# A change to a kernel

A Trainium2 kernel in raw Bass. Each change is traced through the code before it is run; then its result is given, and at the end why.

## The inputs

From the reference program:

~~~python
kernel_name = 'mk_xattn_ffn_d2_seqx_r8_f5d6c7'
~~~

The reference program's inputs, by name, type and shape:

~~~text
x: float32 [16, 100, 256]
ctx_512: float32 [16, 1444, 64]
L0_xattn_Wq: float32 [2048, 256]
L0_xattn_w_kc_q: float32 [16, 128, 192]
L0_xattn_w_kc_kv: float32 [16, 128, 64]
L0_xattn_W_qr: float32 [16, 192, 64]
L0_xattn_W_kr: float32 [16, 64, 64]
L0_xattn_Wo: float32 [256, 2048]
L0_ffn_router_w: float32 [8, 256]
L0_ffn_Wg: float32 [8, 688, 256]
L0_ffn_Wu: float32 [8, 688, 256]
L0_ffn_Wd: float32 [8, 256, 688]
L1_xattn_Wq: float32 [256, 256]
L1_xattn_Wkv_expand: float32 [512, 64]
L1_xattn_Wout: float32 [256, 256]
L1_ffn_gate_w: float32 [16, 256]
L1_ffn_w1: float32 [16, 256, 176]
L1_ffn_w2: float32 [16, 176, 256]
L1_ffn_sw1: float32 [1, 256, 176]
L1_ffn_sw2: float32 [1, 176, 256]
~~~

## The kernel

This version passes the check below. Parts that the changes do not touch are left out, as marked.

~~~python
from contextlib import ExitStack
import concourse.bass as bass
from concourse import mybir
ALU = mybir.AluOpType
ACT = mybir.ActivationFunctionType
F32 = mybir.dt.float32
F32R = mybir.dt.float32r
BF16 = mybir.dt.bfloat16
U32 = mybir.dt.uint32
AX = mybir.AxisListType
P = 128
B, S, D = 16, 100, 256
SK, DC = 1444, 64
H = 16
K0, DQ, R0 = 128, 192, 64
KD = D // P
CB = 4
CH = CB * S
NC = B // CB
HALF = DQ // 2
KT = -(-SK // P)
SKP = KT * P
# ... lines 23 to 30 left out
class Core:
    def __init__(self, nc, ctx):
        self.nc, self.ctx = nc, ctx
        self.banks = ctx.enter_context(nc.psum_tensor("banks", [P, 8, PSUM_COLS], F32))
        self.psum = [self.banks[:, i, :] for i in range(8)]
        self.stats = fixed(ctx, nc, "stats", [S, B, 6])
        self.sems = []
    def batch_stats(self, X, b):
        return self.nc.vector.bn_stats(self.stats[:, b, :], X[:, b, :])
    def sem(self, name):
        self.sems.append(self.nc.alloc_semaphore(name=name))
        return self.sems[-1]
# ... lines 43 to 45 left out
        self.sems = []
def fixed(ctx, nc, name, shape, dtype=F32):
# ... lines 48 to 55 stand in the diff
        dve = core.sem(tag + "dve")
        var_ready = core.sem(tag + "var")
        std_ready = core.sem(tag + "std")
        xn_ready = core.sem(tag + "xn")
        turned = core.sem(tag + "turned")
        hi_ready = core.sem(tag + "hi")
        with nc.Block() as block:
            @block.sync
            def _(sp):
                if loads:
                    loads(sp)
# ... lines 67 to 72 stand in the diff
                step = B - known
                def chained(ins):
                    nonlocal step
                    step += 1
                    ins.then_inc(dve, 1)
# ... lines 78 to 85 left out
                nc.vector.scalar_tensor_tensor(var, diff, 0.25, sq, ALU.mult, ALU.add).then_inc(var_ready, 1)
# ... lines 87 to 89 left out
                chained(nc.vector.tensor_tensor(y2, rstd, rstd, ALU.mult))
                chained(nc.vector.tensor_tensor(y2, y2, var, ALU.mult))
# ... lines 92 to 98 stand in the diff
                    v.wait_ge(hi_ready, n + 1)
                    hi = XH[:, k, c * CH:(c + 1) * CH]
                    nc.vector.tensor_tensor(XL[:, k, c * CH:(c + 1) * CH], psum[n][:, 0:CH], as_f32(hi), ALU.subtract)
            @block.scalar
            def _(act):
# ... lines 104 to 107 left out
                for n in range(NC * KD):
                    c, k = divmod(n, KD)
                    act.wait_ge(turned, n + 1)
                    nc.scalar.activation(XH[:, k, c * CH:(c + 1) * CH], psum[n][:, 0:CH], ACT.Copy).then_inc(hi_ready, 1)
            @block.tensor
# ... lines 113 to 124 stand in the diff
    for lh, ll, rh, rl in parts:
        todo += [(lh, rh), (lh, rl), (ll, rh)]
    for n, (lhs, rhs) in enumerate(todo):
# ... lines 128 to 142 stand in the diff
    def load(self, sp):
        dram = self.dram
        sp.dma_start(self.wq[:], dram["Wq"].rearrange("(h k) d -> k h d", k=K0)).then_inc(self.in_q, 16)
        sp.dma_start(self.wkq[:], dram["w_kc_q"].rearrange("h k q -> k h q")).then_inc(self.in_q, 16)
        sp.dma_start(self.wqr[:], dram["W_qrT"]).then_inc(self.in_r, 16)
        sp.dma_start(self.wkr[:], dram["W_krT"]).then_inc(self.in_r, 16)
        sp.dma_start(self.wo[:], dram["WoT"].rearrange("(h k) d -> k h d", k=K0)).then_inc(self.in_o, 16)
        sp.dma_start(self.wkv[:], dram["w_kc_kv"].rearrange("h k q -> k h q")).then_inc(self.in_o, 16)
def fold_weights(core, w, AH, AL, M2, BB):
    nc, psum = core.nc, core.psum
    wq, wkq, wqr, wkr, wo, wkv = w.wq, w.wkq, w.wqr, w.wkr, w.wo, w.wkv
# ... lines 154 to 159 left out
    with nc.Block() as block:
# ... lines 161 to 182 left out
        def _(act):
            for h in range(H):
                act.wait_ge(a_ready, h + 1)
                nc.scalar.activation(AH[:, :, h, :], psum[h % 2][:, 0:KD * DQ].rearrange("p (k q) -> p k q", k=KD),
                                     ACT.Copy).then_inc(a_hi, 1)
            for h in range(H):
                act.wait_ge(mb_ready, h + 1)
                nc.scalar.activation(BB[(h % 2) * DC:(h % 2 + 1) * DC, h // 2, :], psum[4 + h % 2][0:DC, 0:D],
                                     ACT.Copy).then_inc(b_out, 1)
        @block.vector
        def _(v):
            for h in range(H):
                v.wait_ge(a_hi, h + 1)
                nc.vector.tensor_tensor(AL[:, :, h, :], psum[h % 2][:, 0:KD * DQ].rearrange("p (k q) -> p k q", k=KD),
                                        as_f32(AH[:, :, h, :]), ALU.subtract).then_inc(a_lo, 1)
            for h in range(H):
# ... lines 199 to 215 stand in the diff
        q_ready = core.sem("lq_q")
        mul_half = core.sem("lq_mulhalf")
# ... lines 218 to 222 left out
        sent = [core.sem(f"lq_sent{i}") for i in range(SLOTS)]
        with nc.Block() as block:
            @block.sync
            def _(sp):
# ... lines 227 to 236 stand in the diff
                            for o in range(2):
                                sp.dma_start(queries[c * CB:(c + 1) * CB].rearrange("b p h s -> p h b s")[row * DC:(row + 1) * DC, 2 * j + o],
                                             as_f32(part[o * DC:(o + 1) * DC, j % SLOTS, :]).rearrange("p (b s) -> p b s", b=CB)
                                             ).then_inc(sent[j % SLOTS], 16)
                for s in sent:
                    sp.wait_ge(s, 16 + 64 * NC * HP // SLOTS)
# ... lines 243 to 268 left out
            def _(v):
# ... lines 270 to 277 left out
                for c in range(NC):
                    for h in range(H):
# ... lines 280 to 287 left out
                                last.then_inc(mul_half, 1)
# ... lines 289 to 294 stand in the diff
            def _(pool):
# ... lines 296 to 308 left out
            def _(act):
                for c in range(NC):
                    for j in range(HP):
# ... lines 312 to 323 stand in the diff
    NF = QT * KC
# ... lines 325 to 372 stand in the diff
        odd_sum = core.sem("at_oddsum")
# ... lines 374 to 377 left out
        turned = core.sem("at_turned")
# ... lines 379 to 387 left out
        ct_ready = core.sem("at_ct")
        out_ready = core.sem("at_out")
# ... lines 390 to 402 stand in the diff
                sp.dma_start(as_f32(QB[r][1 + row:2 + row, :]).rearrange("o (t p) -> o t p", p=P),
                             as_f32(part[:, :])).then_inc(m_in, 16)
        def divisors(sp, b):
            sp.wait_ge(exp_done, emptied(sums_tile(b, 1)))
            for o in range(2):
                sp.dma_start(SR[o * (H // 2):(o + 1) * (H // 2), :],
                             SU[o * DC:o * DC + 1, :, :].rearrange("o p (j s) -> o (p j) s", s=S)).then_inc(sr_in, 16)
            sp.wait_ge(recip, b_val(b) + 1)
            sp.dma_start(recips[b_val(b)], RR[:]).then_inc(rr_out, 16)
            sp.wait_ge(rr_out, b_val(b) * 16 + 32)
            sp.wait_ge(ct_ready, b_val(b) + 1)
            for o in range(2):
# ... lines 415 to 453 stand in the diff
            return ring_base(b) + 2 * n + o + (n >= 2 * SUM_AT + 2 and b is not FIRST) + (n >= 2 * SUM0_AT + 2)
# ... lines 455 to 466 left out
        def max_pair(pe, b, i):
# ... lines 468 to 475 left out
            for f in pieces(i):
                t, j = divmod(f, KC)
                rows = slice((f % 2) * DC, (f % 2 + 1) * DC)
# ... lines 479 to 505 left out
        def sum_even(v, b, n):
# ... lines 507 to 510 left out
            if t == 0:
                ins = nc.vector.tensor_copy(acc, tile_of(n, 0))
            elif t < KT - 1:
                ins = nc.vector.tensor_tensor(acc, acc, tile_of(n, 0), ALU.add)
            else:
                if b is not FIRST:
                    v.wait_ge(sum_done, b_val(b) * 2 + (p - 1))
                ins = nc.vector.tensor_tensor(ES[:, p, 0, :], acc, tile_of(n, 0), ALU.add)
            ins.then_inc(even_sum, 1)
        def sum_odd(pool, b, n):
# ... lines 521 to 529 left out
            first = tile_of(n - 1, 1) if t == 1 else EA[:]
# ... lines 531 to 552 left out
        def divide(v, b):
# ... lines 554 to 561 stand in the diff
                last = nc.tensor.matmul(psum[F0 + 1][0:S, 0:D], CT[:, j, :], BB[:, j, :], start=j == 0, stop=j == H // 2 - 1)
# ... lines 563 to 567 left out
        class Batch:
            def __init__(self, turn, r):
                self.turn, self.r = turn + r // BUFS, r % BUFS
            def __add__(self, n):
                return Batch(self.turn, self.r + n)
        def b_val(b):
            return b.turn * BUFS + b.r
        def b_mod(b):
            return b.r
        FIRST = Batch(0, 0)
# ... lines 578 to 584 left out
        with nc.Block() as block:
# ... lines 586 to 620 stand in the diff
                    for n in range(NS):
# ... lines 622 to 627 left out
            @block.scalar
# ... lines 629 to 637 stand in the diff
                def odd_sums_to(b, n):
                    p, t = divmod(n, KT)
# ... lines 640 to 666 left out
            @block.tensor
# ... lines 668 to 674 stand in the diff
                    max_pair(pe, FIRST, i)
                turn_max(pe, FIRST)
                def scores(b, n):
                    r = b_mod(b)
                    p, t = divmod(n, KT)
                    keys = slice(t * P, (t + 1) * P)
# ... lines 681 to 688 left out
                def values(b, n):
# ... lines 690 to 693 left out
                    for o in range(2):
                        last = nc.tensor.matmul(psum[CTX][o * DC:(o + 1) * DC, 0:CH], KV[b_mod(b)][:, t, :], tile_of(n, o),
                                                start=t == 0, stop=t == KT - 1)
                    last.then_inc(av_done, 1)
# ... lines 698 to 703 stand in the diff
                            max_pair(pe, b + 1, 2 * m)
# ... lines 705 to 735 left out
            def _(v):
# ... lines 737 to 760 stand in the diff
                max_low(v, FIRST)
                for part in range(2):
# ... lines 763 to 791 left out
class Chain:
    def __init__(self, eng, sem):
        self.eng, self.sem, self.done = eng, sem, 0
# ... lines 795 to 802 left out
class Dispatch:
    G = 4
    USED = 48
    PITCH = 128
    def __init__(self, core, keep, stage, dram, tag, X, ident, E, tok, grouped, normed, buffers=None):
        nc = core.nc
        self.core, self.dram, self.tag, self.X, self.ident, self.E = core, dram, tag, X, ident, E
        self.tok, self.tiles, self.grouped, self.normed = tok, most_tiles(E, tok), grouped, normed
# ... lines 811 to 818 left out
        self.XN = fixed(stage, nc, tag + "XN", [S, B, D]) if buffers is None else buffers[0]
# ... lines 820 to 831 left out
        self.small = fixed(stage, nc, tag + "small", [S, 8, B])
# ... lines 833 to 839 left out
        self.one = fixed(stage, nc, tag + "one", [S, B, E])
        self.two = fixed(stage, nc, tag + "two", [S, B, E])
        self.both = fixed(stage, nc, tag + "both", [S, B + 1, E], BF16)
# ... lines 843 to 845 left out
        self.before = fixed(stage, nc, tag + "before", [S, E, E])
# ... lines 847 to 863 left out
        self.loaded = core.sem(tag + "loaded")
# ... lines 865 to 870 left out
        self.turned = core.sem(tag + "turned")
# ... lines 872 to 982 left out
        nc, psum, vec = self.core.nc, self.core.psum, self.core.nc.vector
        E, G, tiles, pieces, grouped, X, XN, w = self.E, self.G, self.tiles, self.pieces, self.grouped, self.X, self.XN, self.w
        stats, small = self.core.stats, self.small
# ... lines 986 to 1017 left out
        sc, top, idx, idf, one, two = self.sc, self.top, self.idx, self.idf, self.one, self.two
# ... lines 1019 to 1057 left out
        over, used, start, before, past, tef = self.over, self.used, self.start, self.before, self.past, self.tef
# ... lines 1059 to 1114 left out
class GatedWeights:
    BUFS, NU, TR, NT = 2, 2, 116, 6
    def __init__(self, core, ctx, dram):
        nc = core.nc
        self.dram = dram
        self.stage_u = [fixed(ctx, nc, f"m0_stage_u{u}", [P, KD, self.NU, self.TR * self.NT]) for u in range(self.BUFS)]
        self.stage_d = [fixed(ctx, nc, f"m0_stage_d{u}", [self.TR, self.NT, D]) for u in range(self.BUFS)]
        self.up_in = [core.sem(f"m0_up_in{u}") for u in range(self.BUFS)]
        self.down_in = [core.sem(f"m0_down_in{u}") for u in range(self.BUFS)]
# ... lines 1124 to 1131 left out
class GatedRows:
    BUFS, HT = 4, TOK // P
    def __init__(self, core, ctx):
        nc = core.nc
        self.xg = fixed(ctx, nc, "e0_xg", [P, self.BUFS, self.HT, D])
        self.x_in = [core.sem(f"e0_x_in{u}") for u in range(self.BUFS)]
# ... lines 1138 to 1147 left out
        weights = GatedWeights(core, ctx, dram)
        rows = GatedRows(core, ctx)
# ... lines 1150 to 1154 left out
                def _(sp):
                    latents.load(sp)
                    d.sync(sp)
                    sp.wait_ge(d.experts_known, 1)
                    e = weights.expert_of(sp, d.tile_expert, 0)
                    weights.load_up(sp, e, 0)
                    weights.load_down(sp, e, 0)
                    sp.wait_ge(d.rows_stored, 16)
                @block.gpsimd
                def _(pool):
                    d.gpsimd(pool)
                    pool.wait_ge(d.rows_stored, 16)
                    pool.wait_ge(d.lists_known, 1)
                    rows.gather(pool, d, 0)
                @block.tensor
                def _(pe):
                    d.tensor_scores(pe)
                    causal.project_keys(pe, latents, range(KEYS_FIRST))
                    d.tensor_ranks(pe)
                    causal.project_keys(pe, latents, range(KEYS_FIRST, NC * KD))
                    causal.project_values(pe, latents, range(VALUES_FIRST))
                    d.tensor_lists(pe)
                    causal.project_values(pe, latents, range(VALUES_FIRST, B))
                @block.scalar
                def _(act):
                    d.scalar(act)
                    causal.move_keys(act, range(KEYS_FIRST))
                    d.scalar_shares(act)
                    causal.move_keys(act, range(KEYS_FIRST, NC * KD))
                    causal.move_values(act)
                @block.vector
                def _(v):
                    d.vector(v)
        gated_experts(core, X, ident, d, weights, rows, results, causal)
def gated_experts(core, X, ident, d, weights, rows, results, causal):
    nc, psum = core.nc, core.psum
    BUFS, NU, TR, NT, tiles = weights.BUFS, weights.NU, weights.TR, weights.NT, d.tiles
    I, tag = TR * NT, "e0_"
    HT = TOK // P
    LAG = 2
    HB = 3
# ... lines 1196 to 1216 left out
        turned = core.sem(tag + "turned")
# ... lines 1218 to 1240 left out
                def load(k, u):
                    e = weights.expert_of(sp, d.tile_expert, k)
                    if k >= BUFS:
                        sp.wait_ge(ul_ready, k + 1)
                    weights.load_up(sp, e, u)
                    if k >= BUFS:
                        sp.wait_ge(dl_ready, k * NT + NT)
                    weights.load_down(sp, e, u)
# ... lines 1249 to 1439 left out
    I, TR, NT = 176, 88, 2
    def __init__(self, core, ctx, dram):
        nc = core.nc
        self.dram = dram
        self.up = fixed(ctx, nc, "m1_up", [P, E1 + 1, KD, self.I])
        self.down = fixed(ctx, nc, "m1_down", [self.TR, E1 + 1, self.NT, D])
        self.loaded = nc.alloc_semaphore(name="m1_weights")
    def load(self, sp):
        sp.dma_start(self.up[:].rearrange("p e k i -> p e (k i)"),
                     self.dram["m1_up"].rearrange("e p k n i -> p e (k n i)")).then_inc(self.loaded, 16)
        sp.dma_start(self.down[:].rearrange("p e t d -> p e (t d)"),
                     self.dram["m1_down"].rearrange("e p t d -> p e (t d)")).then_inc(self.loaded, 16)
def grouped_moe(core, dram, X, ident, normed, results, weights, buffers, out):
    nc, psum = core.nc, core.psum
    UW, DW, I, TR, NT = weights.up, weights.down, weights.I, weights.TR, weights.NT
# ... lines 1455 to 1465 left out
            def _(sp):
                d.sync(sp)
                sp.wait_ge(d.rows_stored, 16)
            @block.gpsimd
            def _(pool):
                d.gpsimd(pool)
# ... lines 1472 to 1517 left out
            def _(v):
                d.vector(v)
        grouped_experts(core, X, ident, d, shared, weights, normed, results, out)
def grouped_experts(core, X, ident, d, shared, weights, normed, results, out):
    nc, psum = core.nc, core.psum
    UW, DW, I, TR, NT, tiles = weights.up, weights.down, weights.I, weights.TR, weights.NT, d.tiles
    XBUFS, YBUFS = 6, 4
    XB, HB, TB, YB = 0, 2, 4, 6
    PAIRS, ADD_AT = B // 2, 3
# ... lines 1527 to 1535 left out
        turned = core.sem("g_turned")
# ... lines 1537 to 1550 left out
            def _(sp):
                for k in range(tiles):
                    sp.wait_ge(y_done, k + 1)
                    sp.dma_start(results[k * TOK1:(k + 1) * TOK1], ys[:, k % YBUFS, :]).then_inc(stored[k % YBUFS], 16)
                for b in range(B):
                    sp.wait_ge(added, b + 1)
                    sp.dma_start(out[b], X[:, b, :]).then_inc(written, 16)
                sp.wait_ge(written, 16 * B)
# ... lines 1559 to 1669 left out
    def __init__(self, core, ctx, dram):
        nc = core.nc
        self.dram = dram
        self.wk = fixed(ctx, nc, "c_wk", [DC, D])
        self.wv = fixed(ctx, nc, "c_wv", [DC, D])
        self.lat = fixed(ctx, nc, "c_lat", [DC, B * S])
        self.loaded = core.sem("ca_latents")
    def load(self, sp):
        for t, name in ((self.lat, "c_lat"), (self.wk, "c_wk"), (self.wv, "c_wv")):
            sp.dma_start(t[:], self.dram[name]).then_inc(self.loaded, 16)
# ... lines 1680 to 1683 left out
        self.core, self.dram = core, dram
        self.wq = fixed(ctx, nc, "c_wq", [P, KD, D])
        self.wo = fixed(ctx, nc, "c_wo", [P, KD, D])
# ... lines 1687 to 1690 left out
        self.loaded = nc.alloc_semaphore(name="ca_loaded")
# ... lines 1692 to 1695 left out
    def load(self, sp):
        for t, name in ((self.wq, "c_wq"), (self.wo, "c_wo"), (self.mask, "c_mask"), (self.blocks, "c_blocks")):
            sp.dma_start(t[:], self.dram[name]).then_inc(self.loaded, 16)
# ... lines 1699 to 1726 left out
def causal_attention(core, dram, X, ident, causal, later):
    nc, psum = core.nc, core.psum
    HT = H // KD
    SCALE = HD ** -0.5
    wq, wo, mask, blocks, KTT, V = causal.wq, causal.wo, causal.mask, causal.blocks, causal.KTT, causal.V
    with ExitStack() as ctx:
        XH = fixed(ctx, nc, "XH_c", [P, KD, B * S], F32R)
        XL = fixed(ctx, nc, "XL_c", [P, KD, B * S], F32R)
# ... lines 1735 to 1738 left out
        QT = fixed(ctx, nc, "c_QT", [P, KD, B * S])
# ... lines 1740 to 1742 left out
        parts = core.sem("ca_parts")
# ... lines 1744 to 1748 left out
            def _(pe):
                pe.wait_ge(parts, 1)
                for n, (k, c) in enumerate(tiles):
                    cols = slice(c * CH, (c + 1) * CH)
                    last = split_products(nc, psum[n][:, 0:CH], [(wqh[:, j, k * P:(k + 1) * P], wql[:, j, k * P:(k + 1) * P],
                                                                  XH[:, j, cols], XL[:, j, cols]) for j in range(KD)])
                    last.then_inc(proj, 1)
            @block.scalar
            def _(act):
                for n in range(0, len(tiles), 2):
                    k, c = tiles[n]
                    act.wait_ge(proj, n + 1)
                    nc.scalar.activation(QT[:, k, c * CH:(c + 1) * CH], psum[n][:, 0:CH], ACT.Copy)
# ... lines 1762 to 1778 left out
        PR = [fixed(ctx, nc, f"c_PR{u}", [S, HT, S]) for u in range(2)]
# ... lines 1780 to 1782 left out
        HB = HT // 2
        SC, TB, OB, LB = 0, 4, 6, 7
# ... lines 1785 to 1811 left out
        with nc.Block() as block:
            @block.tensor
            def _(pe):
# ... lines 1815 to 1827 left out
                def turn(n, u, first):
# ... lines 1829 to 1832 left out
                    for h in range(HT):
                        ins = nc.tensor.transpose(psum[TB + h // HB][0:S, (h % HB) * S:(h % HB + 1) * S], PR[u][:, h, :],
# ... lines 1835 to 1905 left out
            def _(v):
# ... lines 1907 to 1930 left out
                def step(i, w):
# ... lines 1932 to 1951 left out
                    if has(i, 1, B):
# ... lines 1953 to 1960 left out
                        nc.vector.tensor_tensor(O[:].rearrange("p (h d) -> p h d", h=H),
                                                psum[OB][0:S, 0:D].rearrange("p (h d) -> p h d", h=H),
# ... lines 1963 to 1986 stand in the diff
                AH = fixed(stage, nc, "AH", [P, KD, H, DQ], F32R)
# ... lines 1988 to 1999 stand in the diff
        grouped = GroupedWeights(core, ctx, dram)
        causal_attention(core, dram, X, ident, causal, grouped.load)
# ... lines 2002 to 2043 left out
def more_layouts(a, out):
# ... lines 2045 to 2048 left out
    E, I, NI, TR = 8, 688, 696, 116
# ... lines 2050 to 2058 left out
    wkv = a["L1_xattn_Wkv_expand"]
# ... lines 2060 to 2065 left out
    E, I, TR = 16, 176, 88
# ... lines 2067 to 2080 left out
def kernel(**inputs):
# ... lines 2082 to 2086 left out
    arrays, dram = {}, {}
    for name, a in layouts(inputs).items():
        a = _np.ascontiguousarray(a)
        arrays[f"in_{name}"] = a
        dram[name] = nc.dram_tensor(f"in_{name}", a.shape, _mybir.dt.from_np(a.dtype), kind="ExternalInput").ap()
# ... lines 2092 to 2095 left out
~~~

## The check

Each version is built for the chip and then run in the instruction-level simulator with its race detector on. The run must end, and the outputs must be finite and agree with the reference within bounds. A version can fail by a data race, a semaphore race, a deadlock, NaN or inf, wrong values, a read of memory that it has not written, or a refusal by the build. The simulator fills memory that was never written with NaN and refuses most reads of bytes that still belong to an earlier tile.

## Change 1, to the kernel above

~~~diff
--- before.py
+++ after.py
@@ -48,8 +48,9 @@
     return ctx.enter_context(nc.sbuf_tensor(name, shape, dtype))
 def as_f32(ap):
     return ap.bitcast(F32)
-def layernorm(core, tag, X, XN, ident, XH, XL, known=0, loads=None, first=None):
+def layernorm(core, tag, X, XN, ident, XH, XL, known=0, loads=None, first=None, arrive=None, ident_in=None):
     nc, psum = core.nc, core.psum
+    ring = XN.shape[1]
     with ExitStack() as ctx:
         stats = core.stats
         small = fixed(ctx, nc, tag + "small", [S, 8, B])
@@ -67,6 +68,8 @@
             @block.vector
             def _(v):
                 for b in range(known, B):
+                    if arrive and b % CB == 0:
+                        v.wait_ge(arrive[b // CB], 16)
                     core.batch_stats(X, b).then_inc(dve, 1)
                 mean, var, std, rstd, diff, sq, y2 = (small[:, i, :] for i in range(7))
                 me, qe, mo, qo = (stats[:, :, i] for i in (1, 2, 4, 5))
@@ -92,7 +95,9 @@
                 chained(nc.vector.tensor_scalar(y2, y2, -0.5, 1.5, ALU.mult, ALU.add))
                 chained(nc.vector.tensor_tensor(rstd, rstd, y2, ALU.mult))
                 for b in range(B):
-                    nc.vector.tensor_scalar(XN[:, b, :], X[:, b, :], small[:, 0, b:b + 1], small[:, 3, b:b + 1],
+                    if b >= ring and b % CB == 0:
+                        v.wait_ge(turned, ((b - ring) // CB + 1) * KD)
+                    nc.vector.tensor_scalar(XN[:, b % ring, :], X[:, b, :], small[:, 0, b:b + 1], small[:, 3, b:b + 1],
                                             ALU.subtract, ALU.mult).then_inc(xn_ready, 1)
                 for n in range(NC * KD):
                     c, k = divmod(n, KD)
@@ -113,12 +118,14 @@
             def _(pe):
                 if first:
                     first[0](pe)
+                if ident_in:
+                    pe.wait_ge(ident_in, 16)
                 for n in range(NC * KD):
                     c, k = divmod(n, KD)
                     pe.wait_ge(xn_ready, (c + 1) * CB)
                     for t in range(CB):
                         last = nc.tensor.transpose(psum[n][:, t * S:(t + 1) * S],
-                                                   XN[:, c * CB + t, k * P:(k + 1) * P], ident[0:S, 0:S])
+                                                   XN[:, (c * CB + t) % ring, k * P:(k + 1) * P], ident[0:S, 0:S])
                     last.then_inc(turned, 1)
 def split_products(nc, out, parts, first=True, last=True):
     todo = []
@@ -128,15 +135,15 @@
         ins = nc.tensor.matmul(out, lhs, rhs, start=first and n == 0, stop=last and n == len(todo) - 1)
     return ins
 class FoldInputs:
-    def __init__(self, core, ctx, dram):
-        nc = core.nc
+    def __init__(self, core, dram, arena):
         self.dram = dram
-        self.wq = fixed(ctx, nc, "wq", [K0, H, D])
-        self.wkq = fixed(ctx, nc, "wkq", [K0, H, DQ])
-        self.wqr = fixed(ctx, nc, "wqr", [R0, H, DQ])
-        self.wkr = fixed(ctx, nc, "wkr", [R0, H, DC])
-        self.wo = fixed(ctx, nc, "wo", [K0, H, D])
-        self.wkv = fixed(ctx, nc, "wkv", [K0, H, DC])
+        at = 0
+        def view(parts, inner):
+            nonlocal at
+            at += H * inner
+            return arena[0:parts, at - H * inner:at].rearrange("p (h i) -> p h i", h=H)
+        self.wq, self.wkq, self.wqr = view(K0, D), view(K0, DQ), view(R0, DQ)
+        self.wkr, self.wo, self.wkv = view(R0, DC), view(K0, D), view(K0, DC)
         self.in_q = core.sem("fw_in_q")
         self.in_r = core.sem("fw_in_r")
         self.in_o = core.sem("fw_in_o")
@@ -199,17 +206,129 @@
                 v.wait_ge(mb_ready, h + 1)
                 nc.vector.tensor_copy(M2[:, :, h, :],
                                       psum[2 + h % 2][0:HALF, 0:2 * DC].rearrange("p (a c) -> p a c", a=2)).then_inc(m_out, 1)
-def latent_queries(core, dram, XH, XL, AH, AL, M2, queries, normed):
+class LatentKeys:
+    BUFS, ROT, PAD = 3, 11, -1.0e30
+    KR = SK // 2
+    QW = -(-H * S // P) * P
+    def __init__(self, core, ctx, dram, arena):
+        nc = core.nc
+        self.core, self.dram = core, dram
+        at = 0
+        def view(cols):
+            nonlocal at
+            at += cols
+            return arena[:, at - cols:at]
+        self.QS, self.QB = ([fixed(ctx, nc, name, [P, self.QW], F32R)] for name in ("QS0", "QB0"))
+        self.KH, self.KB = ([fixed(ctx, nc, name, [P, SKP], F32R)] for name in ("KH0", "KB0"))
+        self.KV = [view(KT * DC).rearrange("p (t c) -> p t c", t=KT)]
+        self.raw, self.ropeT = (view(2 * SK).rearrange("p (r s) -> p r s", r=2) for _ in range(2))
+        self.rawk, self.prodk = (view(KT * DC).rearrange("p (t c) -> p t c", t=KT) for _ in range(2))
+        self.ropek = view(2 * KT * DC).rearrange("p (r t c) -> p r t c", r=2, t=KT)
+        self.rest = arena[:, at:]
+        self.prod = view(8 * CH)[0:HALF].rearrange("p (u n c) -> p u n c", u=2, n=4)
+        self.rot = view(8 * CH)[0:HALF].rearrange("p (u n c) -> p u n c", u=4, n=2)
+        self.consts = core.sem("at_consts")
+        self.rows_set = core.sem("at_rowsset")
+        self.pads = core.sem("at_pads")
+        self.q_in = [core.sem(f"at_q{r}") for r in range(self.BUFS)]
+        self.kv_in = core.sem("at_kvin")
+        self.rot_step = core.sem("at_rotstep")
+        self.kh_ready = core.sem("at_kh")
+        self.k_ready = core.sem("at_k")
+    def more_buffers(self, ctx):
+        nc = self.core.nc
+        for r in range(1, self.BUFS):
+            self.QS.append(fixed(ctx, nc, f"QS{r}", [P, self.QW], F32R))
+            self.QB.append(fixed(ctx, nc, f"QB{r}", [P, self.QW], F32R))
+            self.KH.append(fixed(ctx, nc, f"KH{r}", [P, SKP], F32R))
+            self.KB.append(fixed(ctx, nc, f"KB{r}", [P, SKP], F32R))
+            self.KV.append(fixed(ctx, nc, f"KV{r}", [P, KT, DC])[:])
+    def key_loads(self, sp, b):
+        sp.dma_start(self.raw, self.dram["ctx_T"][b]).then_inc(self.kv_in, 16)
+        sp.dma_start(self.rawk, self.dram["ctx_k"][b]).then_inc(self.kv_in, 16)
+    def rope_loads(self, sp):
+        sp.dma_start(self.ropeT, self.dram["rope_T"]).then_inc(self.consts, 16)
+        sp.dma_start(self.ropek, self.dram["rope_k"]).then_inc(self.consts, 16)
+    def query_loads(self, sp, queries, b, r):
+        sp.dma_start(as_f32(self.QS[r][:, 0:H * S]), queries[b].rearrange("p h s -> p (h s)")).then_inc(self.q_in[r], 16)
+        sp.dma_start(as_f32(self.QB[r][DC:, 0:H * S]),
+                     queries[b].rearrange("p h s -> p (h s)")[0:DC]).then_inc(self.q_in[r], 16)
+    def end_pads(self, ops, r):
+        ops.memset(as_f32(self.QS[r][:, H * S:]), 0.0)
+        ops.memset(as_f32(self.QB[r][DC:, H * S:]), 0.0)
+        ops.memset(as_f32(self.KH[r][:, SK:]), 0.0)
+        return ops.memset(as_f32(self.KB[r][DC:, SK:]), 0.0)
+    ROWS_SET, PADS_FIRST = 3, 3
+    def first_batch(self, v, slot):
+        vec, QB, KB = self.core.nc.vector, self.QB[0], self.KB[0]
+        if slot == 1:
+            vec.memset(as_f32(QB[0:DC, :]), 0.0).then_inc(self.rows_set, 1)
+        elif slot == 2:
+            vec.memset(as_f32(KB[0:DC, :]), 0.0).then_inc(self.rows_set, 1)
+        elif slot == 3:
+            v.wait_ge(self.rows_set, 1)
+            vec.memset(as_f32(QB[0:1, :]), 1.0).then_inc(self.pads, 1)
+        elif slot == 4:
+            v.wait_ge(self.rows_set, 2)
+            vec.memset(as_f32(KB[0:3, :]), 1.0).then_inc(self.rows_set, 1)
+        elif slot == 5:
+            v.wait_ge(self.rows_set, self.ROWS_SET)
+            vec.memset(as_f32(KB[0:1, 0:SK]), 0.0)
+            vec.memset(as_f32(KB[0:1, SK:]), self.PAD).then_inc(self.pads, 1)
+        elif slot == 6:
+            self.end_pads(vec, 0).then_inc(self.pads, 1)
+        elif 8 <= slot < 8 + self.ROT - 1:
+            if slot == 8:
+                v.wait_ge(self.consts, 32)
+            self.rotate_part(v, vec, 0, slot - 8)
+        elif slot in (23, 25):
+            self.rotate_part(v, vec, 0, self.ROT - 1 + (slot - 23) // 2)
+    HIGH_AT = (20, 21)
+    def rotate_part(self, eng, ops, b, i):
+        r, KR = b % self.BUFS, self.KR
+        raw, rawk, prodk, ropeT, ropek = self.raw, self.rawk, self.prodk, self.ropeT, self.ropek
+        def parts_done(n):
+            eng.wait_ge(self.rot_step, b * self.ROT + n)
+        half = slice((i % 2) * KR, (i % 2 + 1) * KR)
+        if i == 0:
+            eng.wait_ge(self.kv_in, b * 32 + 32)
+        if i < 4:
+            row = i // 2
+            ins = ops.tensor_tensor(raw[:, row, half], raw[:, row, half], ropeT[:, row, half], ALU.mult)
+        elif i < 6:
+            a, z = (i - 4) * DC // 2, (5 - i) * DC // 2
+            ins = ops.tensor_tensor(prodk[:, :, a:a + DC // 2], rawk[:, :, z:z + DC // 2],
+                                    ropek[:, 1, :, a:a + DC // 2], ALU.mult)
+        elif i == 6:
+            parts_done(6)
+            ins = ops.tensor_tensor(rawk, rawk, ropek[:, 0], ALU.mult)
+        elif i < 9:
+            half = slice((i - 7) * KR, (i - 6) * KR)
+            parts_done(4)
+            ins = ops.tensor_tensor(raw[:, 0, half], raw[:, 0, half], raw[:, 1, half], ALU.add)
+        elif i == 9:
+            parts_done(7)
+            ins = ops.tensor_tensor(self.KV[r], rawk, prodk, ALU.add)
+        else:
+            half = slice((i - 10) * KR, (i - 9) * KR)
+            parts_done(10)
+            eng.wait_ge(self.kh_ready, b * 2 + (i - 9))
+            ins = ops.tensor_tensor(self.KB[r][DC:, half], raw[DC:, 0, half], as_f32(self.KH[r][DC:, half]), ALU.subtract)
+        ins.then_inc(self.k_ready if i == self.ROT else self.rot_step, 1)
+    def keys_high(self, act, b, part):
+        half = slice(part * self.KR, (part + 1) * self.KR)
+        act.wait_ge(self.rot_step, b * self.ROT + 9)
+        self.core.nc.scalar.activation(self.KH[b % self.BUFS][:, half], self.raw[:, 0, half], ACT.Copy).then_inc(self.kh_ready, 1)
+def latent_queries(core, dram, XH, XL, AH, AL, M2, queries, normed, keys):
     nc, psum = core.nc, core.psum
     SLOTS, BUFS, TURNS = 2, 2, 4
     HP = H // 2
     with ExitStack() as ctx:
         rope = fixed(ctx, nc, "rope_q", [HALF, 4, S])
-        prod = fixed(ctx, nc, "rope_prod", [HALF, 2, 4, CH])
-        rot = fixed(ctx, nc, "rotated", [HALF, TURNS, 2, CH])
+        prod, rot = keys.prod, keys.rot
         out_h = fixed(ctx, nc, "q_out_h", [P, SLOTS, CH], F32R)
         out_l = fixed(ctx, nc, "q_out_l", [P, SLOTS, CH], F32R)
-        zeros = fixed(ctx, nc, "zeros", [Dispatch.PITCH - S, B, D])
+        zeros = fixed(ctx, nc, "zeros", [Dispatch.PITCH - S, 1, D])
         zeros_set = core.sem("lq_zeros")
         cleared = core.sem("lq_cleared")
         rope_in = core.sem("lq_rope")
@@ -227,10 +346,17 @@
                 sp.dma_start(rope[:], dram["rope_q"]).then_inc(rope_in, 16)
                 sp.wait_ge(zeros_set, 1)
                 for rows in normed:
-                    sp.dma_start(rows.rearrange("(b p) d -> p b d", p=Dispatch.PITCH)[S:], zeros[:]).then_inc(cleared, 16)
+                    sp.dma_start(rows.rearrange("(b p) d -> p b d", p=Dispatch.PITCH)[S:],
+                                 zeros[:].to_broadcast([Dispatch.PITCH - S, B, D])).then_inc(cleared, 16)
+                keys.key_loads(sp, 0)
+                keys.rope_loads(sp)
                 for s in sent:
                     sp.sem_inc(s, 16)
                 for c in range(NC):
+                    if c == 2:
+                        for s in sent:
+                            sp.wait_ge(s, 16 + 64 * HP // SLOTS)
+                        keys.query_loads(sp, queries, 0, 0)
                     for j in range(HP):
                         sp.wait_ge(lo_done, c * HP + (BUFS + j + 1))
                         for row, part in enumerate((out_h, out_l)):
@@ -289,6 +415,8 @@
                         last.then_inc(mul_done, 1)
                         if c * H + h >= 4 and h % 2 == 0:
                             low(*divmod(c * HP + h // 2 - 2, HP))
+                        if h % 2:
+                            keys.first_batch(v, c * HP + h // 2)
                 low(NC - 1, HP - 2)
                 low(NC - 1, HP - 1)
             @block.gpsimd
@@ -312,12 +440,13 @@
                         act.wait_ge(qq_ready, c * HP + (TURNS // 2 + j + 1))
                         act.wait_ge(sent[j % SLOTS], c * (64 * HP // SLOTS) + (16 + 64 * (j // SLOTS)))
                         nc.scalar.activation(out_h[:, j % SLOTS, :], psum[4 + j % 2][:, 0:CH], ACT.Copy).then_inc(hi_done, 1)
-def latent_attention(core, dram, X, ident, queries, recips, BB):
+                        if c * HP + j in keys.HIGH_AT:
+                            keys.keys_high(act, 0, keys.HIGH_AT.index(c * HP + j))
+def latent_attention(core, X, ident, queries, recips, BB, keys):
     nc, psum, banks = core.nc, core.psum, core.banks
-    BUFS = 3
+    BUFS = keys.BUFS
     HP = H // 4
     QT = -(-H * S // P)
-    QW = QT * P
     NS = 2 * KT
     KC, KW = 3, 482
     KAT = [0, 481, SK - KW]
@@ -325,48 +454,32 @@
     NP = -(-NF // 2)
     SB = 4
     EB = 8
-    KR = SK // 2
-    PAD = -1.0e30
     S0, F0, CTX, ACC = 0, 4, 6, 7
     SUM_AT, SUM0_AT, TURN_AT = 2, 8, 10
     RECIP_AT, CT_AT = 9, 14
     ROT_AT = (3, 4, 5, 6, 8, 9, 10, 11, 13, 14)
     HI_AT, LO_AT = (17, 18), (20, 21)
-    ROT = 11
+    ROT = keys.ROT
     ADDS = KT - 1
     with ExitStack() as ctx:
-        QS = [fixed(ctx, nc, f"QS{r}", [P, QW], F32R) for r in range(BUFS)]
-        QB = [fixed(ctx, nc, f"QB{r}", [P, QW], F32R) for r in range(BUFS)]
-        KH = [fixed(ctx, nc, f"KH{r}", [P, SKP], F32R) for r in range(BUFS)]
-        KB = [fixed(ctx, nc, f"KB{r}", [P, SKP], F32R) for r in range(BUFS)]
-        KV = [fixed(ctx, nc, f"KV{r}", [P, KT, DC]) for r in range(BUFS)]
-        raw = fixed(ctx, nc, "raw", [P, 2, SK])
-        rawk = fixed(ctx, nc, "rawk", [P, KT, DC])
-        prodk = fixed(ctx, nc, "prodk", [P, KT, DC])
-        ropeT = fixed(ctx, nc, "ropeT", [P, 2, SK])
-        ropek = fixed(ctx, nc, "ropek", [P, 2, KT, DC])
+        keys.more_buffers(ctx)
+        QS, QB, KH, KB, KV = keys.QS, keys.QB, keys.KH, keys.KB, keys.KV
         R = fixed(ctx, nc, "R", [P, EB, 2, CH])
         EA = fixed(ctx, nc, "EA", [P, CH])
-        ES = fixed(ctx, nc, "ES", [P, 2, 2, CH])
+        ES = keys.rest[:, 12 * CH:16 * CH].rearrange("p (g o c) -> p g o c", g=2, o=2)
         ones = fixed(ctx, nc, "ones", [P, DC])
         PM = fixed(ctx, nc, "PM", [P, NF])
         NM = fixed(ctx, nc, "NM", [P, QT])
         MH = fixed(ctx, nc, "MH", [QT, P], F32R)
         ML = fixed(ctx, nc, "ML", [QT, P], F32R)
-        CU = [fixed(ctx, nc, f"CU{r}", [P, 2, CH]) for r in range(BUFS)]
-        SU = fixed(ctx, nc, "SU", [DC + 1, 2, CH])
+        CU = [keys.rest[:, r * 2 * CH:(r + 1) * 2 * CH].rearrange("p (g c) -> p g c", g=2) for r in range(BUFS)]
+        SU = keys.rest[0:DC + 1, 6 * CH:8 * CH].rearrange("p (g c) -> p g c", g=2)
         SR = fixed(ctx, nc, "SR", [H, S])
         RR = fixed(ctx, nc, "RR", [H, S])
-        RS = fixed(ctx, nc, "RS", [P, H // 2, S])
-        CT = fixed(ctx, nc, "CT", [P, H // 2, S])
-        consts = core.sem("at_consts")
-        rows_set = core.sem("at_rowsset")
-        pads = core.sem("at_pads")
-        q_in = [core.sem(f"at_q{r}") for r in range(BUFS)]
-        kv_in = core.sem("at_kvin")
-        rot_step = core.sem("at_rotstep")
-        kh_ready = core.sem("at_kh")
-        k_ready = core.sem("at_k")
+        RS, CT = (keys.rest[:, at * CH:(at + 2) * CH].rearrange("p (h s) -> p h s", s=S) for at in (8, 10))
+        consts, pads, q_in, kv_in = keys.consts, keys.pads, keys.q_in, keys.kv_in
+        rot_step, kh_ready, k_ready = keys.rot_step, keys.kh_ready, keys.k_ready
+        rows_in = core.sem("at_rowsin")
         s_ready = core.sem("at_s")
         exp_done = core.sem("at_exp")
         even_sum = core.sem("at_evensum")
@@ -390,13 +503,6 @@
         res_done = core.sem("at_res")
         def tile_of(n, o):
             return R[:, n % EB, o, :]
-        def key_loads(sp, b):
-            sp.dma_start(raw[:], dram["ctx_T"][b]).then_inc(kv_in, 16)
-            sp.dma_start(rawk[:], dram["ctx_k"][b]).then_inc(kv_in, 16)
-        def query_loads(sp, b, r):
-            sp.dma_start(as_f32(QS[r][:, 0:H * S]), queries[b].rearrange("p h s -> p (h s)")).then_inc(q_in[r], 16)
-            sp.dma_start(as_f32(QB[r][DC:, 0:H * S]),
-                         queries[b].rearrange("p h s -> p (h s)")[0:DC]).then_inc(q_in[r], 16)
         def max_rows(sp, b, r):
             sp.wait_ge(ml_ready, b + 1)
             for row, part in enumerate((MH, ML)):
@@ -415,39 +521,9 @@
                 shares = recips[b_val(b)].rearrange("(x h) s -> x h s", x=2)[o:o + 1]
                 sp.dma_start(RS[o * DC:(o + 1) * DC], shares.to_broadcast([DC, H // 2, S])).then_inc(rs_in, 16)
         def rotate_part(eng, ops, b, i):
-            r = b_mod(b)
-            def parts_done(n):
-                eng.wait_ge(rot_step, b_val(b) * ROT + n)
-            half = slice((i % 2) * KR, (i % 2 + 1) * KR)
-            if i == 0:
-                eng.wait_ge(kv_in, b_val(b) * 32 + 32)
-            if i < 4:
-                row = i // 2
-                ins = ops.tensor_tensor(raw[:, row, half], raw[:, row, half], ropeT[:, row, half], ALU.mult)
-            elif i < 6:
-                a, z = (i - 4) * DC // 2, (5 - i) * DC // 2
-                ins = ops.tensor_tensor(prodk[:, :, a:a + DC // 2], rawk[:, :, z:z + DC // 2],
-                                        ropek[:, 1, :, a:a + DC // 2], ALU.mult)
-            elif i == 6:
-                parts_done(6)
-                ins = ops.tensor_tensor(rawk[:], rawk[:], ropek[:, 0], ALU.mult)
-            elif i < 9:
-                half = slice((i - 7) * KR, (i - 6) * KR)
-                parts_done(4)
-                ins = ops.tensor_tensor(raw[:, 0, half], raw[:, 0, half], raw[:, 1, half], ALU.add)
-            elif i == 9:
-                parts_done(7)
-                ins = ops.tensor_tensor(KV[r][:], rawk[:], prodk[:], ALU.add)
-            else:
-                half = slice((i - 10) * KR, (i - 9) * KR)
-                parts_done(10)
-                eng.wait_ge(kh_ready, b_val(b) * 2 + (i - 9))
-                ins = ops.tensor_tensor(KB[r][DC:, half], raw[DC:, 0, half], as_f32(KH[r][DC:, half]), ALU.subtract)
-            ins.then_inc(k_ready if i == ROT else rot_step, 1)
+            keys.rotate_part(eng, ops, b_val(b), i)
         def keys_high(act, b, part):
-            half = slice(part * KR, (part + 1) * KR)
-            act.wait_ge(rot_step, b_val(b) * ROT + 9)
-            nc.scalar.activation(KH[b_mod(b)][:, half], raw[:, 0, half], ACT.Copy).then_inc(kh_ready, 1)
+            keys.keys_high(act, b_val(b), part)
         def ring_base(b):
             return b_val(b) * (2 * NS + 2) - (0 if b is FIRST else 1)
         def score_tile(b, n, o):
@@ -554,8 +630,8 @@
             v.wait_ge(rs_in, b_val(b) * 32 + 32)
             v.wait_ge(cu_done, b_val(b) * 2 + 3)
             v.wait_ge(out_ready, b_val(b) + 1)
-            nc.vector.tensor_tensor(CT[:].rearrange("p h s -> p (h s)"), CU[b_mod(b)][:].rearrange("p g c -> p (g c)"),
-                                    RS[:].rearrange("p h s -> p (h s)"), ALU.mult).then_inc(ct_ready, 1)
+            nc.vector.tensor_tensor(CT.rearrange("p h s -> p (h s)"), CU[b_mod(b)].rearrange("p g c -> p (g c)"),
+                                    RS.rearrange("p h s -> p (h s)"), ALU.mult).then_inc(ct_ready, 1)
         def project(pe, b):
             pe.wait_ge(ct_ready, b_val(b) + 2)
             for j in range(H // 2):
@@ -586,35 +662,30 @@
             @block.sync
             def _(sp):
                 sp.sem_inc(rr_out, 16)
-                key_loads(sp, 0)
-                sp.dma_start(ropeT[:], dram["rope_T"]).then_inc(consts, 16)
-                sp.dma_start(ropek[:], dram["rope_k"]).then_inc(consts, 16)
-                sp.wait_ge(pads, BUFS)
-                query_loads(sp, 0, 0)
-                query_loads(sp, 1, 1)
-                sp.wait_ge(k_ready, 1)
-                key_loads(sp, 1)
+                keys.key_loads(sp, 1)
+                keys.query_loads(sp, queries, 1, 1)
+                for r in range(1, BUFS):
+                    sp.dma_start(as_f32(QB[r][0:DC, :]), as_f32(QB[0][0:DC, :])).then_inc(rows_in, 16)
+                    sp.dma_start(as_f32(KB[r][0:DC, :]), as_f32(KB[0][0:DC, :])).then_inc(rows_in, 16)
+                sp.wait_ge(rows_in, 64)
                 max_rows(sp, 0, 0)
                 sp.wait_ge(k_ready, 2)
-                key_loads(sp, 2)
+                keys.key_loads(sp, 2)
                 def step(b, has_next, has_keys):
                     if b is not FIRST:
                         divisors(sp, before(b))
                     if has_keys:
                         sp.wait_ge(av_done, b_val(b) * NS + EB)
-                        query_loads(sp, b_val(b + 2), b_mod(b + 2))
+                        keys.query_loads(sp, queries, b_val(b + 2), b_mod(b + 2))
                         sp.wait_ge(k_ready, b_val(b) + 3)
                         if not (isinstance(b.turn, int) and b_val(b) == B - BUFS):
-                            key_loads(sp, b_val(b + 3))
+                            keys.key_loads(sp, b_val(b + 3))
                     if has_next:
                         max_rows(sp, b_val(b + 1), b_mod(b + 1))
                 steps(sp, step)
                 divisors(sp, LAST)
             @block.gpsimd
             def _(pool):
-                pool.wait_ge(consts, 32)
-                pool.wait_ge(pads, BUFS)
-                pool.wait_ge(k_ready, 1)
                 for i in range(ROT - 1):
                     rotate_part(pool, nc.gpsimd, FIRST + 1, i)
                 def step(b, has_next, has_keys):
@@ -629,9 +700,6 @@
             def _(act):
                 act.sem_inc(exp_done, SB)
                 act.sem_inc(cu_done, 1)
-                act.wait_ge(pads, BUFS)
-                for part in range(2):
-                    keys_high(act, FIRST, part)
                 max_high(act, FIRST)
                 for part in range(2):
                     keys_high(act, FIRST + 1, part)
@@ -668,7 +736,6 @@
             def _(pe):
                 pe.sem_inc(av_done, EB)
                 pe.sem_inc(out_ready, 1)
-                pe.wait_ge(pads, BUFS)
                 pe.wait_ge(q_in[0], 32)
                 pe.wait_ge(k_ready, 1)
                 for i in range(NP):
@@ -698,6 +765,9 @@
                 def step(b, has_next, has_keys):
                     for m in range(NS // 2):
                         if has_next and m == 0:
+                            if b is FIRST:
+                                pe.wait_ge(pads, keys.PADS_FIRST + BUFS - 1)
+                                pe.wait_ge(rows_in, 64)
                             pe.wait_ge(k_ready, b_val(b) + 2)
                             pe.wait_ge(q_in[b_mod(b + 1)], (b + 1).turn * 32 + 32)
                         if has_next and 2 * m < NP:
@@ -737,24 +807,8 @@
                 v.sem_inc(ct_ready, 1)
                 v.sem_inc(even_sum, EB)
                 v.memset(ones[:], 1.0)
-                for r in range(BUFS):
-                    v.memset(as_f32(QS[r][:, H * S:]), 0.0)
-                    v.memset(as_f32(QB[r][DC:, H * S:]), 0.0)
-                    v.memset(as_f32(QB[r][0:DC, :]), 0.0)
-                    v.memset(as_f32(KH[r][:, SK:]), 0.0)
-                    v.memset(as_f32(KB[r][DC:, SK:]), 0.0)
-                    v.memset(as_f32(KB[r][0:DC, :]), 0.0).then_inc(rows_set, 1)
-                v.wait_ge(rows_set, BUFS)
-                for r in range(BUFS):
-                    v.memset(as_f32(QB[r][0:1, :]), 1.0)
-                    v.memset(as_f32(KB[r][0:3, :]), 1.0).then_inc(rows_set, 1)
-                v.wait_ge(rows_set, 2 * BUFS)
-                for r in range(BUFS):
-                    v.memset(as_f32(KB[r][0:1, 0:SK]), 0.0)
-                    v.memset(as_f32(KB[r][0:1, SK:]), PAD).then_inc(pads, 1)
-                v.wait_ge(consts, 32)
-                for i in range(ROT + 1):
-                    rotate_part(v, nc.vector, FIRST, i)
+                for r in range(1, BUFS):
+                    keys.end_pads(nc.vector, r).then_inc(pads, 1)
                 for i in range(NP):
                     reduce_pair(v, FIRST, i)
                 batch_max(v, FIRST)
@@ -1963,24 +2017,29 @@
                                                 rsum[:].rearrange("p (h o) -> p h o", o=1).to_broadcast([S, H, HD]),
                                                 ALU.mult).then_inc(on_ready, 1)
                 steps(v, step)
+ARENA = H * (2 * D + 2 * DQ + 2 * DC)
 def model(nc, dram, out):
     with ExitStack() as ctx:
         core = Core(nc, ctx)
         X = fixed(ctx, nc, "X", [S, B, D])
         ident = fixed(ctx, nc, "ident", [P, P])
-        loaded = core.sem("loaded")
+        rows_in = [core.sem(f"rows_in{c}") for c in range(NC)]
+        ident_in = core.sem("ident_in")
         queries = nc.dram_tensor("queries", (B, P, H, S), F32).ap()
         recips = nc.dram_tensor("recips", (B, H, S), F32).ap()
         normed = [nc.dram_tensor(f"normed{i}", (Dispatch.PITCH * B, D), F32).ap() for i in range(2)]
         results = [nc.dram_tensor(f"results{i}", (RESULTS, D), F32).ap() for i in range(2)]
-        with nc.Block() as block:
-            @block.sync
-            def _(sp):
-                sp.dma_start(X[:], dram["x"].rearrange("b s d -> s b d")).then_inc(loaded, 16)
-                sp.dma_start(ident[:], dram["ident"]).then_inc(loaded, 16)
-                sp.wait_ge(loaded, 32)
         with ExitStack() as layer:
             BB = fixed(layer, nc, "BB", [P, H // 2, D])
+            arena = fixed(layer, nc, "arena", [P, ARENA])
+            weights = FoldInputs(core, dram, arena)
+            keys = LatentKeys(core, layer, dram, arena)
+            def first_loads(sp):
+                rows = dram["x"].rearrange("b s d -> s b d")
+                for c in range(NC):
+                    sp.dma_start(X[:, c * CB:(c + 1) * CB], rows[:, c * CB:(c + 1) * CB]).then_inc(rows_in[c], 16)
+                sp.dma_start(ident[:], dram["ident"]).then_inc(ident_in, 16)
+                weights.load(sp)
             with ExitStack() as stage:
                 XH = fixed(stage, nc, "XH_a", [P, KD, B * S], F32R)
                 XL = fixed(stage, nc, "XL_a", [P, KD, B * S], F32R)
@@ -1988,12 +2047,11 @@
                 AL = fixed(stage, nc, "AL", [P, KD, H, DQ], F32R)
                 M2 = fixed(stage, nc, "M2", [HALF, 2, H, DC])
                 with ExitStack() as norm:
-                    XN = fixed(norm, nc, "XN_a", [S, B, D])
-                    weights = FoldInputs(core, norm, dram)
-                    layernorm(core, "ln0_", X, XN, ident, XH, XL, 0, weights.load)
-                    fold_weights(core, weights, AH, AL, M2, BB)
-                latent_queries(core, dram, XH, XL, AH, AL, M2, queries, normed)
-            latent_attention(core, dram, X, ident, queries, recips, BB)
+                    XN = fixed(norm, nc, "XN_a", [S, 2 * CB, D])
+                    layernorm(core, "ln0_", X, XN, ident, XH, XL, 0, first_loads, None, rows_in, ident_in)
+                fold_weights(core, weights, AH, AL, M2, BB)
+                latent_queries(core, dram, XH, XL, AH, AL, M2, queries, normed, keys)
+            latent_attention(core, X, ident, queries, recips, BB, keys)
         core.release()
         causal = Causal(core, ctx, dram)
         gated_moe(core, dram, X, ident, normed[0], results[0], causal)
~~~

### Trace

1. The hunks in order.
 - `layernorm` gains `arrive`, `ident_in` and `ring = XN.shape[1]`; XN is indexed modulo `ring`, with a new wait on `turned`.
 - `FoldInputs` becomes six views of `arena`.
 - `LatentKeys` is new: QS/QB/KH/KB for slot 0, arena views for KV[0], raw, ropeT, rawk, prodk, ropek, prod, rot and `rest`, the moved semaphores, and batch 0's preparation.
 - `latent_queries` takes prod and rot from the arena, shrinks `zeros` and broadcasts it, issues batch 0's loads, and calls `first_batch` (vector) and `keys_high` (scalar).
 - `latent_attention` puts CU, SU, RS, CT and ES in `keys.rest`, adds `rows_in`, drops startup waits, and forwards `rotate_part` and `keys_high` to `keys`.
 - `model` drops the first block, loads X in four parts and narrows XN to 8 batches.

2. Arena columns. `ARENA` = 16*(512+384+128) = 16384. The fold views take 16*(256+192+192+64+256+64) = 16384, an exact fit. With KT = 12, the key views take 768 + 2*2888 + 2*768 + 1536 = 9616. prod and rot take 3200 each, ending at 16016. `rest` has 6768 columns: CU 0-2400, SU 2400-3200, RS 3200-4000, CT 4000-4800, ES 4800-6400. Nothing overlaps inside one phase.

3. SBUF bytes. X 16384, ident 512, stats 384, BB 8192, arena 65536, slot-0 buffers 2*6656+2*6144 = 25600: 116608. Stage: XH and XL 25600, AH and AL 49152, M2 8192: 82944, giving 199552. The norm adds 8192+512 = 208256. `latent_queries` adds rope 1600, out_h and out_l 6400, zeros 1024 = 208576. The Trainium skill gives about 208 KiB usable, 212992 bytes. The printed attention buffers total 116608 + 57344 + 25600 + 1600 + about 2300 = 203450. These printed sums fit.

4. Does the XN ring lose data? At b = 8 the vector waits `turned` >= 2, which follows both transposes of c = 0, the readers of slots 0-3. At b = 12 it waits for 4, closing slots 4-7. The tensor engine needs `xn_ready` 4 and 8 for those, already produced, so there is no cycle. The Trainium skill states that matmuls complete in program order, so an increment on the last transpose covers the group. Callers with 16 batches get ring 16 and never wait.

5. X and ident arrivals. The vector waits `arrive[b // CB]` >= 16 at b = 0, 4, 8, 12, before each part is read. The tensor engine waits `ident_in` 16 before the transposes. Each semaphore has one DMA, so no count is shared.

6. Query reload at c == 2. Each slot receives 4 DMAs of 16 for each of 4 values of j in a chunk, so chunk 0 brings `sent` to 16+256 = 272. Could chunk 1's increments meet that early? Scalar waits `c * 256 + 16 + 64 * (j // SLOTS)` before refilling a slot, so the next group cannot be issued until the preceding one is complete. The read of `queries[0]` is ordered.

7. Batch 0 preparation on vector, slots 0 to 31. Slots 1 and 2 clear QB and KB rows; slot 3 waits `rows_set` 1, slot 4 waits 2, slot 5 waits 3; `pads` ends at 3. Each overwriting memset therefore waits for the clear. Slots 8-17 run parts 0-9 after `consts` 32 and `kv_in` 32. Scalar at 20 and 21 waits `rot_step` 9, reached in slot 16. Slot 23 needs `kh_ready` 1; `low` for index 21 just before it already requires scalar to have passed index 20. Slot 25 needs 2, after `low` of index 23. No deadlock is visible.

8. Startup of attention. Removed waits: `pads` on four engines, `consts` and `k_ready` on pool, and `k_ready` 1 before the second key load. Batch 0's work now lies in the earlier block, whose vector stream had waited for `consts` and `kv_in`. Rows for slots 1 and 2 come by DMA from slot 0; `sp.wait_ge(rows_in, 64)` precedes `max_rows(sp, 0, 0)`, so the source is not altered during the copy. The tensor engine waits `pads` >= 3+2 and `rows_in` 64 before the first use of slot 1. End pads touch columns SK: or H*S: and partitions the DMAs do not write.

9. Now the forwarded helpers. Before, `rotate_part` used `r = b_mod(b)`, which is `b.r`, and indexed `KV[r]`, `KB[r]`, `KH[r]`. Now `keys.rotate_part(eng, ops, b_val(b), i)` passes `b.turn * BUFS + b.r`, and the method computes `r = b % self.BUFS` before indexing the Python list `self.KV[r]`. For batch 0 (literal 0) and FIRST + 1 (turn 0, value 1) this is a plain int: r = 0 and 1.

10. Is `b.turn` always a Python int? The kernel says otherwise: `if not (isinstance(b.turn, int) and b_val(b) == B - BUFS)`. `steps(sp, step)` also receives the engine, and `Batch` carries the residue apart from the turn so that `b_mod` never takes a remainder. With B = 16 and BUFS = 3, a repeated turn of three steps has residues 0, 1, 2 as ints while the turn is a loop value. The body of `steps` is left out; the `isinstance` line is the printed evidence that a non-int turn occurs.

11. A middle trip: turn = loop value t, b.r = 0. Preparation of b + 2 gives Batch(t, 2). Then `b_val` = t*3+2, an expression, and `% 3` acts on that expression rather than returning the stored 2. `self.KV[r]` in part 9, `self.KB[r]` in parts 10-11 and `self.KH[b % self.BUFS]` in `keys_high` index ordinary lists of three tensors; a list index must be an integer at build time. A runtime value has no integer there, so construction stops with an index type error. `query_loads` escapes this because its `r` still comes from `b_mod`. The waits `b * self.ROT + n` remain legal expressions, as they were with `b_val(b) * ROT`.

12. Remaining places. The `zeros` broadcast repeats a DMA source, which the Trainium skill allows. CT, CU and RS rearrangements merge contiguous dims. `shares` and SU views keep their shapes. None of these fails.

13. Weighing. Ordering, aliasing and printed space close with the lines quoted. The modulo on `b_val(b)` is the one fault found; it would be met during construction, ahead of any simulation. The doubt is whether the unseen `steps` really supplies a non-int turn, or the expression folds back to an int. The forecast is a refusal by the build.

Verdict before the run: the build refuses it (chance of passing: 35 in 100).

### Result

The version passed the check. It also gave the right result on a Trainium2 chip.

## Why change 1 passed

A near version failed with a data race:

~~~text
RaceCondition: Serialization hazard (Pool instruction with Q7 core 4 writing SBUF partitions 64-79 then Pool instruction with Q7 core 0 writing SBUF partitions 64-79): the earlier instruction is Pool instruction #134 and engine Pool is only synchronized with Pool instructions through #133 when the current instruction issues; two Q7 cores both reading, or both writing, the same 16 SBUF partitions at the same time can corrupt data and hang the Pool engine (seen on trn2 hardware). Make the Pool engine wait for the earlier instruction's completion before it issues the current one.
Earlier instruction:
[cut]
~~~

From that version to this one:

~~~diff
--- before.py
+++ after.py
@@ -687,6 +687,4 @@
             @block.gpsimd
             def _(pool):
-                for r in range(1, BUFS):
-                    keys.end_pads(nc.gpsimd, r).then_inc(pads, 1)
                 for i in range(ROT - 1):
                     rotate_part(pool, nc.gpsimd, FIRST + 1, i)
@@ -810,4 +808,6 @@
                 v.sem_inc(even_sum, EB)
                 v.memset(ones[:], 1.0)
+                for r in range(1, BUFS):
+                    keys.end_pads(nc.vector, r).then_inc(pads, 1)
                 for i in range(NP):
                     reduce_pair(v, FIRST, i)
~~~

Slots 1 and 2 need their padding set before use, and `end_pads` mixes start partitions: `self.QS[r][:, H * S:]` and `self.KH[r][:, SK:]` start at 0, while `self.QB[r][DC:, H * S:]` and `self.KB[r][DC:, SK:]` start at 64. No wait stands between the four memsets.

On Pool this races. In a memset from partition 0, core 4 writes partitions 64-79; in one from 64, core 0 does. The near version called `keys.end_pads(nc.gpsimd, r)`. Its message names exactly core 4, then core 0, on 64-79, with Pool synchronized only through #133 while the earlier instruction is #134. It does not name the memsets: likely a full-height one followed by a `DC:` one. The rule comes from the message; the Trainium skill agrees that consecutive Pool instructions are no barrier between Q7 cores.

The line that avoids it is `keys.end_pads(nc.vector, r).then_inc(pads, 1)`: no Q7 core takes part. The old kernel's pad memsets were also on `v`.

Pool keeps `for i in range(ROT - 1)`, parts 0 to 9, whose operands all start at partition 0; the `DC:` parts 10 and 11 are not among them. The tensor engine meets the pads through `pe.wait_ge(pads, keys.PADS_FIRST + BUFS - 1)`, that is 5.

The trace in hindsight. Step 11 went wrong: "A runtime value has no integer there, so construction stops with an index type error." It assumed that `b.turn` reaches the list index as a runtime value. Step 10 took this from the `isinstance(b.turn, int)` test, which shows only that the author allowed for a non-int turn; step 10 itself noted that the body of `steps` is left out. The printed lines did not settle the question, so no refusal followed from them. The build shows that `b % self.BUFS` was usable as an index; how `steps` supplies the turn is not printed.

Step 8 checked the end pads against the columns and partitions of the DMAs, and the tensor engine's wait on `pads`. It never asked which engine runs them, though the change of start partition from 0 to `DC` is the riskiest trait of that new helper. The printed `nc.vector` and `range(ROT - 1)` would have closed the question. The space sums, ring waits and `sent` counts of steps 2 to 7 recount correctly.

To carry over. When a helper that takes its engine as an argument writes operands with different start partitions back to back, check which engine it is given: on Pool, overlapping partitions then fall to different Q7 cores and need a wait between the instructions.
